# A change to a kernel

A Trainium2 kernel in raw Bass. Each change is traced through the code before it is run; then its result is given, and at the end why.

## The inputs

From the reference program:

~~~python
kernel_name = 'mk_dlrm_tower_d1_rec_r8_42e1bf'
~~~

The reference program's inputs, by name, type and shape:

~~~text
r_dense_t: float32 [2048, 256]
ids: int32 [2048, 26]
tbl_0: float32 [1250, 64]
tbl_1: float32 [12500, 64]
tbl_2: float32 [1000, 64]
tbl_3: float32 [1250, 64]
tbl_4: float32 [12500, 64]
tbl_5: float32 [1000, 64]
tbl_6: float32 [1000, 64]
tbl_7: float32 [125000, 64]
tbl_8: float32 [125000, 64]
tbl_9: float32 [12500, 64]
tbl_10: float32 [1250, 64]
tbl_11: float32 [125000, 64]
tbl_12: float32 [1250, 64]
tbl_13: float32 [12500, 64]
tbl_14: float32 [1000, 64]
tbl_15: float32 [1000, 64]
tbl_16: float32 [1250, 64]
tbl_17: float32 [12500, 64]
tbl_18: float32 [12500, 64]
tbl_19: float32 [1000, 64]
tbl_20: float32 [1250, 64]
tbl_21: float32 [1250, 64]
tbl_22: float32 [1000, 64]
tbl_23: float32 [1250, 64]
tbl_24: float32 [1000, 64]
tbl_25: float32 [1250, 64]
W_top1: float32 [768, 512]
b_top1: float32 [512]
W_top2: float32 [512, 256]
b_top2: float32 [256]
W_top3: float32 [256, 1]
L0_rec_Wd: float32 [128, 256]
L0_rec_gd: float32 [128]
L0_rec_bd: float32 [128]
L0_rec_Ws: float32 [128, 64]
L0_rec_gs: float32 [128]
L0_rec_bs: float32 [128]
L0_rec_Wsi: float32 [32, 26]
L0_rec_gsi: float32 [32]
L0_rec_bsi: float32 [32]
L0_rec_Wl: float32 [512, 528]
L0_rec_gl: float32 [512]
L0_rec_bl: float32 [512]
~~~

## The kernel

This version passes the check below. Parts that the changes do not touch are left out, as marked.

~~~python
import concourse.bass as bass
from concourse import mybir
from contextlib import ExitStack
F32 = mybir.dt.float32
I32 = mybir.dt.int32
ALU = mybir.AluOpType
ACT = mybir.ActivationFunctionType
AX = mybir.AxisListType
B, DENSE, NF, D, E, P = 2048, 256, 26, 64, 128, 32
MAXD, DIMS = 512, 384
H1, H2 = 512, 256
EPS = 1e-5
BLK = 128
NBLK = B // BLK
STEPS = 4
ROWS = 128
FULL = 4
# ... lines 18 to 20 left out
UNITS = REG // 2
COLS = 1 + UNITS * (FULL + 1)
SPS = 2 * COLS
# ... lines 24 to 26 left out
SQ = 4
TC = P + 2
NS = NBLK * STEPS
SIDE = 2 * P + 2
# ... lines 31 to 33 left out
KT = 5
KL = ZROWS - 128 * (KT - 1)
ZK = DIMS // 128
DK = DENSE // 128
DMA = 16
# ... lines 39 to 56 left out
def dlrm_kernel(nc, dense_t, ids, row_base, tables, ws_t, gs, bs, wsi_t, wd_t, gd, bd, wl_pairs,
                g_of_p, g_of_q, b_of_p, b_of_q, is_p, is_q, identity, gl, bl, w1, b1, w2, b2, w3, out):
    ctx = ExitStack()
    def sb(name, shape, dt=F32):
        return ctx.enter_context(nc.sbuf_tensor(name, shape, dt))
    def pb(name, shape):
        return ctx.enter_context(nc.psum_tensor(name, shape, F32))
    def sem(name):
        return ctx.enter_context(nc.semaphore(name))
    with ctx:
        ident = sb("ident", [128, 128])
        feature_id = sb("feature_id", [ROWS, NBLK * BGA], I32)
        rows = [sb(f"rows{k}", [ROWS, GATHERS[k]], I32) for k in range(STEPS)]
        base = sb("base", [ROWS, GA], I32)
        wc = sb("wc", [2 * D, E])
        wcg = sb("wcg", [2 * D, E])
        wc_e = sb("wc_e", [E, 2 * D])
        gram_w = sb("gram_w", [2 * D, 2 * D])
        NPROJ = FULL + 1 + STEPS * (1 + UNITS)
        proj = sb("proj", [ROWS, NPROJ, P])
        proj_mean = sb("proj_mean", [ROWS, NPROJ])
        gs_b = sb("gs_b", [2 * D, E])
        bs_b = sb("bs_b", [NF, E])
        y_bias = sb("y_bias", [E, P])
        wd = sb("wd", [128, DK, E])
        wd_mean = sb("wd_mean", [128, DK])
# ... lines 83 to 90 stand in the diff
        bp = sb("bp", [128, KT])
        bq = sb("bq", [128, KT])
        isp = sb("isp", [128, KT, P])
        isq = sb("isq", [128, KT, P])
        coef = sb("coef", [128, 4, KT])
        fold = sb("fold", [128, KT, SIDE])
        fold_q = sb("fold_q", [128, KT, P])
        w1_s = sb("w1_s", [128, ZK + DK, H1])
        gl_c = sb("gl_c", [128, ZK])
        bl_c = sb("bl_c", [128, ZK])
        b1_c = sb("b1_c", [128, H1 // 128])
        b1_f = sb("b1_f", [128, H1 // 128])
        w2_s = sb("w2_s", [128, H1 // 128, H2])
        b2_c = sb("b2_c", [128, H2 // 128])
        w3_s = sb("w3_s", [128, H2 // 128])
        emb = [sb(f"emb{k}", [ROWS, GATHERS[k], D]) for k in range(STEPS)]
        emb_t = [sb(f"emb_t{i}", [2 * D, GA // 2 * ROWS]) for i in range(2)]
        quad = sb("quad", [ROWS, GA, D])
        var = sb("var", [ROWS, GA])
        eps = sb("eps", [128, 1])
        std = sb("std", [ROWS, GA])
        rstd = sb("rstd", [ROWS, GA])
        emb_r = [sb(f"emb_r{i}", [ROWS, REG, D]) for i in range(2)]
        emb_s = sb("emb_s", [ROWS, 2, D])
        mix = [sb(f"mix{i}", [2 * D, COLS * P]) for i in range(2)]
        y = sb("y", [E, SPS, P])
        ysq = sb("ysq", [E, SPS, P])
        yvar = sb("yvar", [E, SPS])
        ystd = sb("ystd", [E, SPS])
        yrstd = sb("yrstd", [E, SPS])
# ... lines 121 to 130 stand in the diff
        zc = sb("zc", [BLK, ZROWS])
        zk = sb("zk", [128, KT, BLK])
        stats = sb("stats", [BLK, 6])
        mv = sb("mv", [BLK, 2])
        zstd = sb("zstd", [BLK, 1])
        zrstd = sb("zrstd", [BLK, 1])
        zshift = sb("zshift", [BLK, 1])
        z = sb("z", [BLK, DIMS])
# ... lines 139 to 145 stand in the diff
        ps_y = pb("ps_y", [128, 1024])
        ps_z = pb("ps_z", [128, 512])
        ps_a = pb("ps_a", [128, 512])
# ... lines 149 to 156 stand in the diff
        mlp_w_in = sem("mlp_w_in")
        dense_x_in = sem("dense_x_in")
        dense_h_in = sem("dense_h_in")
        gathered = [sem(f"gathered{k}") for k in range(STEPS)]
        out_done = sem("out_done")
        prep_dve = sem("prep_dve")
        prep_pe = sem("prep_pe")
        prep_act = sem("prep_act")
# ... lines 165 to 181 left out
        yrstd_ready = sem("yrstd_ready")
        v_ready = sem("v_ready")
        gram_psum = sem("gram_psum")
# ... lines 185 to 194 stand in the diff
        zt_ready = sem("zt_ready")
        zc_ready = sem("zc_ready")
        zk_psum = sem("zk_psum")
# ... lines 198 to 207 left out
        h1_psum = sem("h1_psum")
        h1_ready = sem("h1_ready")
        h2_psum = sem("h2_psum")
# ... lines 211 to 219 stand in the diff
        def blocks(engine, body):
            body(0, True, False)
            body(1, False, False)
            with engine.Fori(2, NBLK - 1) as b:
                body(b, False, False)
            body(NBLK - 1, False, True)
        block = ctx.enter_context(nc.Block())
        @block.sync
# ... lines 228 to 244 stand in the diff
            def body(b, first, last):
                if first:
                    dense_for_x(1)
                if not last:
# ... lines 249 to 265 stand in the diff
            def body(b, first, last):
                for k in range(STEPS):
                    n, at = GATHERS[k], sum(GATHERS[:k])
                    if not first:
                        pool.wait_ge(gathered[k], n * DMA * b)
                    pool.tensor_tensor(rows[k][:, :], feature_id[:, bass.ds(b * BGA + at, n)],
                                       base[:, 0:n], ALU.add).then_inc(rows_ready, 1)
                    if not first and k == 0:
                        pool.wait_ge(special_ready, b)
                    elif not first:
# ... lines 276 to 278 left out
                    for g in range(n):
                        pool.indirect_dma_start(
                            out=emb[k][:, g, :], out_offset=None, in_=tables,
                            in_offset=bass.IndirectOffsetOnAxis(ap=rows[k][:, g:g + 1], axis=0),
                        ).then_inc(gathered[k], DMA)
# ... lines 284 to 300 stand in the diff
                n = GATHERS[k] // 2 * ROWS
                nc.scalar.copy(emb_t[par][:, 0:n], ps_t[:, 0:n]).then_inc(emb_t_ready, 1)
            def copy_mix(s, par):
                act.wait_ge(mix_psum, s + 1)
                wait(act, y_psum, 2 * s - 2)
                nc.scalar.copy(mix[par][:, :], ps_m[:, :]).then_inc(mix_ready, 1)
            def std_emb(s, k):
                act.wait_ge(var_ready, s + 1)
                wait(act, rstd_ready, s)
                n = GATHERS[k]
                nc.scalar.activation(std[:, 0:n], var[:, 0:n], ACT.Sqrt, bias=eps[:, 0:1],
                                     scale=1.0 / E).then_inc(std_ready, 1)
            def std_y(s):
                act.wait_ge(yvar_ready, s + 1)
                wait(act, yrstd_ready, s)
# ... lines 316 to 324 stand in the diff
                nc.scalar.activation(zstd[:, :], mv[:, 1:2], ACT.Sqrt, bias=eps[:, 0:1]).then_inc(zstd_ready, 1)
            def square_y(s, h):
                act.wait_ge(y_ready, 2 * s + 1 + h)
                if h == 0:
                    wait(act, yvar_ready, s)
                c = slice(h * SPS // 2, (h + 1) * SPS // 2)
                nc.scalar.activation(ysq[:, c, :], y[:, c, :], ACT.Square).then_inc(ysq_ready, 1)
            def copy_gram(s, b, k):
                act.wait_ge(gram_psum, s + 1)
                if k == 0:
                    wait(act, zc_ready, b)
                src = ps_z[:, 0:SPS // SQ * TC].rearrange("p (g q) -> p q g", q=TC)
# ... lines 337 to 344 stand in the diff
                nc.scalar.copy(zk[:, 0:4, :], ps_a[:, :].rearrange("p (t s) -> p t s", t=4))
                nc.scalar.copy(zk[0:KL, KT - 1, :], ps_b[0:KL, 0:BLK]).then_inc(zk_ready, 1)
            def normalise_z(b):
                act.wait_ge(zshift_ready, b + 1)
                wait(act, z_t_psum, b)
                nc.scalar.activation(z[:, :], ps_a[:, 0:DIMS], ACT.Identity, bias=zshift[:, 0:1],
                                     scale=zrstd[:, 0:1]).then_inc(z_ready, 1)
            def copy_z_t(b):
                act.wait_ge(z_t_psum, b + 1)
                wait(act, h1_psum, b)
                nc.scalar.copy(z_t[:, :, :], ps_b[:, 0:DIMS].rearrange("p (t s) -> p t s", t=ZK)).then_inc(z_t_ready, 1)
            def relu_h1(b):
                act.wait_ge(h1_psum, b + 1)
                wait(act, h2_psum, b)
                for m in range(H1 // 128):
                    last = nc.scalar.activation(h1[:, m, :], ps_a[:, m * BLK:(m + 1) * BLK], ACT.Relu,
                                                bias=b1_f[:, m:m + 1])
# ... lines 362 to 367 stand in the diff
                                                bias=b2_c[:, m:m + 1])
# ... lines 369 to 396 stand in the diff
                            copy_emb_t(i + 3, (k + 3) % STEPS, (k + 1) % 2)
                        copy_mix(i + 1, (k + 1) % 2)
                        if not first:
                            copy_zk(b - 1)
                    if not (last and k >= 2):
                        std_emb(i + 2, (k + 2) % STEPS)
                    if k == 0:
                        if b2:
                            relu_h2(b - 2)
# ... lines 406 to 411 stand in the diff
                    if k != 3:
                        std_y(i)
                    if k != 1 and not (last and k == 3):
                        copy_mix(i + 1, (k + 1) % 2)
                    if k == 0:
                        if b2:
# ... lines 418 to 420 left out
                    if k == 2 and not first:
                        std_z(b - 1)
                    if k > 0:
                        copy_gram(i - 1, b, k - 1)
                    elif not first:
# ... lines 426 to 435 stand in the diff
            copy_gram(NS - 1, b, STEPS - 1)
            relu_h2(b - 1)
# ... lines 438 to 441 left out
            copy_z_t(b)
# ... lines 443 to 446 left out
        def _(dve):
            def quad_form(s, k):
                dve.wait_ge(q_psum, s + 1)
                wait(dve, var_ready, s)
                n = GATHERS[k]
                nc.vector.tensor_tensor(quad[:, 0:n, :], ps_q[:, 0:n * D].rearrange("r (g d) -> r g d", d=D),
                                        emb[k][:, :, :], ALU.mult).then_inc(quad_ready, 1)
            def sum_quad(s, k):
                wait(dve, std_ready, s)
                dve.wait_ge(quad_ready, s + 1)
                n = GATHERS[k]
                nc.vector.tensor_reduce(var[:, 0:n], quad[:, 0:n, :], AX.X, ALU.add).then_inc(var_ready, 1)
            def scale_emb(s, b, k, par):
# ... lines 460 to 464 left out
                wait(dve, mix_psum, s - 1)
                dve.wait_ge(rstd_ready, s + 1)
                nc.vector.tensor_tensor(emb_r[par][:, :, :], emb[k][:, 0:REG, :],
                                        rstd[:, 0:REG].unsqueeze(2).to_broadcast([ROWS, REG, D]),
                                        ALU.mult).then_inc(emb_r_ready, 1)
            def scale_special(b):
                dve.wait_ge(rstd_ready, 4 * b + 1)
                wait(dve, mix_psum, 4 * b)
                nc.vector.tensor_tensor(emb_s[:, :, :], emb[0][:, REG:GA, :],
                                        rstd[:, REG:GA].unsqueeze(2).to_broadcast([ROWS, GA - REG, D]),
                                        ALU.mult).then_inc(special_ready, 1)
            def bias_y(s, h):
                if h == 0:
                    wait(dve, v_ready, s)
# ... lines 479 to 481 left out
                nc.vector.tensor_tensor(y[:, h * n:(h + 1) * n, :], src,
                                        y_bias[:, :].unsqueeze(1).to_broadcast([E, n, P]),
                                        ALU.add).then_inc(y_ready, 1)
            def sum_squares(s):
                dve.wait_ge(ysq_ready, 2 * s + 2)
                nc.vector.tensor_reduce(yvar[:, :], ysq[:, :, :], AX.X, ALU.add).then_inc(yvar_ready, 1)
            def normalise_y(s, b, k, par):
                wait(dve, gram_psum, s - 1)
                dve.wait_ge(x_ready, b + 1)
                xk = x[:, :].rearrange("e (j k g) -> e k g j", j=SQ, k=STEPS)[:, k]
                nc.vector.tensor_copy(v[par][:, :, P].rearrange("e (g j) -> e g j", j=SQ), xk)
# ... lines 493 to 495 left out
                nc.vector.tensor_tensor(v[par][:, :, 0:P], y[:, :, :],
                                        yrstd[:, :].unsqueeze(2).to_broadcast([E, SPS, P]),
                                        ALU.mult).then_inc(v_ready, 1)
            def scale_x(b):
# ... lines 500 to 511 stand in the diff
                nc.vector.tensor_copy(zc[:, SIDE_END - 2:SIDE_END - 1], ps_sum).then_inc(sumx_ready, 1)
            def transpose_gram(b):
                dve.wait_ge(gram_ready, 4 * b + 4)
                wait(dve, zc_ready, b)
                nc.vector.transpose(zt[:, :], gram[:, 0:P, :].rearrange("p q g -> p (q g)")).then_inc(zt_ready, 1)
                wait(dve, zk_psum, b)
# ... lines 518 to 523 left out
            def stats_z(b):
                dve.wait_ge(z_psum, b + 1)
                nc.vector.bn_stats(stats[:, :], ps_a[:, :]).then_inc(stats_ready, 1)
# ... lines 527 to 529 left out
            def shift_z(b):
                dve.wait_ge(zstd_ready, b + 1)
                wait(dve, z_ready, b)
                nc.vector.reciprocal(zrstd[:, :], zstd[:, :]).then_inc(zrstd_ready, 1)
                dve.wait_ge(zrstd_ready, b + 1)
                nc.vector.tensor_scalar(zshift[:, :], zrstd[:, :], mv[:, 0:1], -1.0, ALU.mult,
                                        ALU.mult).then_inc(zshift_ready, 1)
            done = [0]
            def link(instruction):
                done[0] += 1
# ... lines 540 to 546 stand in the diff
            nc.vector.memset(zc[:, SIDE_END - 1:SIDE_END], 1.0)
            nc.vector.memset(v[0][:, :, P + 1], 1.0)
# ... lines 549 to 555 stand in the diff
            assert done[0] == DVE_WC
            link(nc.vector.tensor_tensor(wcg[:, :], wc[:, :], gs_b[:, :], ALU.mult))
            dve.wait_ge(prep_pe, PE_GRAM)
# ... lines 559 to 564 stand in the diff
                                         proj_mean[:, :].unsqueeze(2).to_broadcast([ROWS, NPROJ, P]), ALU.subtract))
            assert done[0] == DVE_PROJ
            dve.wait_ge(x_w_in, 3 * DMA)
            link(nc.vector.tensor_reduce(wd_mean[:, :], wd[:, :, :], AX.X, ALU.add))
            link(nc.vector.scalar_tensor_tensor(
                wd[:, :, :], wd_mean[:, :].unsqueeze(2).to_broadcast([128, DK, E]), -1.0 / E, wd[:, :, :],
                ALU.mult, ALU.add))
            assert done[0] == DVE_WD
            quad_form(0, 0)
# ... lines 574 to 585 stand in the diff
            def fold_norm_over_p():
                dve.wait_ge(wl_in, 7 * DMA)
                a = coef[:, :, :]
                nc.vector.tensor_tensor(a[:, 0], bq[:, :], gp[:, :], ALU.mult)
                nc.vector.tensor_tensor(a[:, 1], bp[:, :], gq[:, :], ALU.mult)
                nc.vector.tensor_tensor(a[:, 2], gp[:, :], gq[:, :], ALU.mult)
                link(nc.vector.tensor_tensor(a[:, 3], bp[:, :], bq[:, :], ALU.mult))
                link(nc.vector.tensor_tensor(fold_q[:, :, :], isq[:, :, :],
                                             a[:, 1].unsqueeze(2).to_broadcast([128, KT, P]), ALU.mult))
                link(nc.vector.tensor_tensor(fold[:, :, P:2 * P], isp[:, :, :],
                                             a[:, 0].unsqueeze(2).to_broadcast([128, KT, P]), ALU.mult))
                link(nc.vector.tensor_tensor(fold[:, :, P:2 * P], fold[:, :, P:2 * P], fold_q[:, :, :], ALU.add))
                nc.vector.tensor_scalar(fold[:, :, SIDE - 1], a[:, 3], float(E), None, ALU.mult)
# ... lines 599 to 617 stand in the diff
                    i = 4 * b + k
                    bias_y(i, 0)
                    bias_y(i, 1)
                    if not (last and k >= 2):
                        sum_quad(i + 2, (k + 2) % STEPS)
                    if k == 2:
                        copy_sumx(b)
# ... lines 625 to 630 stand in the diff
                    if k == 0 and not last:
                        scale_x(b + 1)
                    if k == 2 and not first:
                        shift_z(b - 1)
                    if k == 3 and not last:
# ... lines 636 to 651 stand in the diff
            shift_z(NBLK - 1)
        @block.tensor
        def _(pe):
            mm = nc.tensor.matmul
            def transpose_emb(s, b, k):
                pe.wait_ge(gathered[k], GATHERS[k] * DMA * (b + 1))
                wait(pe, emb_t_ready, s)
                for t in range(GATHERS[k] // 2):
                    last = nc.tensor.transpose(ps_t[:, t * ROWS:(t + 1) * ROWS],
                                               emb[k][:, 2 * t:2 * t + 2, :].rearrange("r g d -> r (g d)"),
                                               ident[:, :])
                last.then_inc(emb_t_psum, 1)
            def apply_gram_w(s, k, par):
                pe.wait_ge(emb_t_ready, s + 1)
                wait(pe, quad_ready, s)
# ... lines 667 to 670 left out
            def project(s, b, k, par):
                pe.wait_ge(emb_r_ready, s + 1)
                pe.wait_ge(special_ready, b + 1)
                wait(pe, mix_ready, s)
# ... lines 675 to 680 left out
                first = FULL + 1 + k * (1 + UNITS)
# ... lines 682 to 685 left out
            def expand(s, par):
                pe.wait_ge(mix_ready, s + 1)
                for h in range(2):
                    wait(pe, y_ready, 2 * s - 1 + h)
                    mm(ps_y[:, h * 512:(h + 1) * 512], wcg[h * D:(h + 1) * D, :], mix[par][h * D:(h + 1) * D, :],
                       start=True, stop=True).then_inc(y_psum, 1)
            def gram_v(s, par):
                pe.wait_ge(v_ready, s + 1)
                wait(pe, gram_ready, s)
                for g in range(SPS // SQ):
                    for j in range(SQ):
                        m = SQ * g + j
                        last = mm(ps_z[32 * j:32 * j + 32, g * TC:(g + 1) * TC], v[par][:, m, 0:P],
                                  v[par][:, m, :], start=True, stop=True)
                last.then_inc(gram_psum, 1)
            def project_x(b):
                pe.wait_ge(dense_x_in, DMA * (b + 1))
# ... lines 703 to 719 stand in the diff
                nc.tensor.transpose(ps_b[0:KL, 0:BLK], zc[:, 128 * (KT - 1):ZROWS], ident[:, :]).then_inc(zk_psum, 1)
            def z_first(b):
                pe.wait_ge(zk_ready, b + 1)
                for t in range(3):
                    mm(ps_a[:, :], zk[:, t, :], wl[:, t, :], start=(t == 0), stop=False)
            def z_second(b):
                for t in range(3, KT):
                    rows = 128 if t < KT - 1 else KL
                    last = mm(ps_a[:, :], zk[0:rows, t, :], wl[0:rows, t, :], start=False, stop=(t == KT - 1))
                last.then_inc(z_psum, 1)
            def transpose_z(b, x_blocks):
                pe.wait_ge(z_ready, b + 1)
                pe.wait_ge(sumx_ready, x_blocks)
                for t in range(ZK):
                    last = nc.tensor.transpose(ps_b[:, t * BLK:(t + 1) * BLK], z[:, t * 128:(t + 1) * 128], ident[:, :])
                last.then_inc(z_t_psum, 1)
            def top1(b, half):
                if half == 0:
                    pe.wait_ge(z_t_ready, b + 1)
                    pe.wait_ge(dense_h_in, DMA * (b + 1))
                for m in range(half * 2, half * 2 + 2):
                    for kt in range(ZK + DK):
                        rhs = z_t[:, kt, :] if kt < ZK else dense_h[:, kt - ZK, :]
                        last = mm(ps_a[:, m * BLK:(m + 1) * BLK], w1_s[:, kt, m * 128:(m + 1) * 128], rhs,
                                  start=(kt == 0), stop=(kt == ZK + DK - 1))
                if half == 1:
                    last.then_inc(h1_psum, 1)
            def top2(b):
                pe.wait_ge(h1_ready, b + 1)
                n = H1 // 128
                for m in range(H2 // 128):
                    for kt in range(n):
                        last = mm(ps_a[:, m * BLK:(m + 1) * BLK], w2_s[:, kt, m * 128:(m + 1) * 128], h1[:, kt, :],
                                  start=(kt == 0), stop=(kt == n - 1))
                last.then_inc(h2_psum, 1)
            def top3(b):
# ... lines 756 to 772 stand in the diff
            pe.wait_ge(prep_dve, DVE_WC)
            nc.tensor.transpose(ps_a[:, 0:2 * D], wc[:, :], ident[:, :]).then_inc(prep_pe, 1)
            pe.wait_ge(prep_act, ACT_WCE)
# ... lines 776 to 788 stand in the diff
            pe.wait_ge(prep_dve, DVE_YBIAS)
            def body(b, first, last):
                b2 = not isinstance(b, int) or b >= 2
                for k in range(STEPS):
                    i = 4 * b + k
                    expand(i, k % 2)
                    if k == 0:
                        if b2:
                            top2(b - 2)
                        if not last:
# ... lines 799 to 834 stand in the diff
            b = NBLK - 1
            gram_v(NS - 1, (NS - 1) % 2)
            top2(b - 1)
            top3(b - 1)
            transpose_z_pairs(b, NBLK)
            z_first(b)
            z_second(b)
            transpose_z(b, NBLK)
            top1(b, 0)
            top1(b, 1)
            top2(b)
            top3(b)
def kernel(**inputs):
    import numpy as np
# ... lines 849 to 854 left out
    wl = f("L0_rec_Wl")
    gsi, bsi = f("L0_rec_gsi"), f("L0_rec_bsi")
    wl_pairs = np.zeros((128, KT, MAXD), wl.dtype)
    of_p = np.zeros((128, KT), np.int64)
    of_q = np.zeros((128, KT), np.int64)
    is_p = np.zeros((128, KT, P), np.float32)
    is_q = np.zeros((128, KT, P), np.float32)
    b_of_p, b_of_q = np.zeros((2, 128, KT), bsi.dtype)
# ... lines 863 to 866 left out
        b_of_p[r, t], b_of_q[r, t] = bsi[p], bsi[q]
        is_p[r, t, p] = is_q[r, t, q] = 1.0
# ... lines 869 to 885 left out
    wsi_t = f("L0_rec_Wsi").T
    proj = np.zeros((ROWS, FULL + 1 + STEPS * (1 + UNITS), P), wsi_t.dtype)
    for k in range(STEPS):
        for h in range(2):
            first = SPS * k + COLS * h
# ... lines 891 to 906 left out
    w1 = f("W_top1")
    arrays = {
# ... lines 909 to 916 left out
        "wd_t": k_tiles(f("L0_rec_Wd").T),
# ... lines 918 to 921 left out
        "g_of_q": gsi[of_q],
        "b_of_p": b_of_p,
        "b_of_q": b_of_q,
        "is_p": is_p,
        "is_q": is_q,
        "identity": np.eye(128, dtype=np.float32),
        "gl": columns(f("L0_rec_gl")[:DIMS]),
        "bl": columns(f("L0_rec_bl")[:DIMS]),
        "w1": k_tiles(np.concatenate([w1[:DIMS], w1[MAXD:]], axis=0)),
        "b1": columns(f("b_top1")),
        "w2": k_tiles(f("W_top2")),
        "b2": columns(f("b_top2")),
        "w3": columns(f("W_top3").reshape(-1)),
    }
# ... lines 936 to 942 stand in the diff
~~~

## The check

Each version is built for the chip and then run in the instruction-level simulator with its race detector on. The run must end, and the outputs must be finite and agree with the reference within bounds. A version can fail by a data race, a semaphore race, a deadlock, NaN or inf, wrong values, a read of memory that it has not written, or a refusal by the build. The simulator fills memory that was never written with NaN and refuses most reads of bytes that still belong to an earlier tile.

## Change 1, to the kernel above

~~~diff
--- before.py
+++ after.py
@@ -83,8 +83,8 @@
         wc_mean = sb("wc_mean", [2 * D, 1])
         gd_c = sb("gd_c", [E, 1])
         bd_c = sb("bd_c", [E, 1])
-        mean_ones = sb("mean_ones", [E, E])
         ones = sb("ones", [E, 1])
+        table_warm = sb("table_warm", [128, 1])
         wl = sb("wl", [128, KT, MAXD])
         gp = sb("gp", [128, KT])
         gq = sb("gq", [128, KT])
@@ -121,10 +121,12 @@
         v = [sb(f"v{i}", [E, SPS, TC]) for i in range(2)]
         dense_x = sb("dense_x", [128, DK, BLK])
         dense_h = sb("dense_h", [128, DK, BLK])
-        xsq = sb("xsq", [E, BLK])
-        xstd = sb("xstd", [E, BLK])
-        xrstd = sb("xrstd", [E, BLK])
-        x_scaled = sb("x_scaled", [E, BLK])
+        xsq = sb("xsq", [BLK, E])
+        xvar = sb("xvar", [BLK, 1])
+        xstd = sb("xstd", [BLK, 1])
+        xrstd = sb("xrstd", [BLK, 1])
+        x_scaled = sb("x_scaled", [BLK, E])
+        x_next = sb("x_next", [E, BLK])
         x = sb("x", [E, BLK])
         gram = sb("gram", [128, TC, BLK // SQ])
         zt = sb("zt", [BLK, P * P])
@@ -139,7 +141,7 @@
         z_t = sb("z_t", [128, ZK, BLK])
         h1 = sb("h1", [128, H1 // 128, BLK])
         h2 = sb("h2", [128, H2 // 128, BLK])
-        score = sb("score", [1, BLK])
+        scores = sb("scores_sb", [BLK, NBLK])
         ps_t = pb("ps_t", [128, 512])
         ps_q = pb("ps_q", [128, 512])
         ps_m = pb("ps_m", [128, 512])
@@ -149,8 +151,10 @@
         ps_b = pb("ps_b", [128, 512])
         ps_sum = ps_b[:, 0:1]
         ps_x = ps_b[:, 384:512]
-        ps_xv = ps_b[:, 256:384]
+        ps_xt = ps_b[:, 256:384]
+        ps_score = ps_a[:, 256:257]
         ids_in = sem("ids_in")
+        ws_in = sem("ws_in")
         interaction_w_in = sem("interaction_w_in")
         x_w_in = sem("x_w_in")
         wl_in = sem("wl_in")
@@ -185,10 +189,11 @@
         gram_ready = sem("gram_ready")
         x_psum = sem("x_psum")
         xsq_ready = sem("xsq_ready")
-        xvar_psum = sem("xvar_psum")
         xstd_ready = sem("xstd_ready")
         xrstd_ready = sem("xrstd_ready")
         x_scaled_ready = sem("x_scaled_ready")
+        xt_psum = sem("xt_psum")
+        x_next_ready = sem("x_next_ready")
         x_ready = sem("x_ready")
         sumx_psum = sem("sumx_psum")
         sumx_ready = sem("sumx_ready")
@@ -211,9 +216,9 @@
         h2_ready = sem("h2_ready")
         score_psum = sem("score_psum")
         score_ready = sem("score_ready")
-        DVE_CONST, DVE_WC, DVE_GRAM, DVE_PROJ, DVE_WD, DVE_YBIAS, DVE_FOLD, DVE_B1, DVE_W1, DVE_WL = 1, 4, 6, 9, 11, 12, 17, 18, 19, 20
-        PE_WCE, PE_GRAM, PE_YBIAS, PE_B1, PE_FOLD = 1, 2, 3, 4, 5
-        ACT_WCE, ACT_FOLD = 1, 2
+        DVE_CONST, DVE_WC, DVE_GRAM, DVE_PROJ, DVE_WD, DVE_YBIAS, DVE_FOLD, DVE_B1, DVE_W1 = 1, 4, 6, 9, 11, 12, 17, 18, 19
+        PE_WCE, PE_GRAM, PE_YBIAS, PE_FOLD, PE_B1 = 1, 2, 3, 4, 5
+        ACT_WCE, ACT_WL, ACT_FOLD = 1, 2, 3
         def wait(engine, semaphore, count):
             if not isinstance(count, int) or count > 0:
                 engine.wait_ge(semaphore, count)
@@ -228,17 +233,16 @@
         def _(sp):
             sp.dma_start(feature_id[:, :], ids).then_inc(ids_in, DMA)
             sp.dma_start(base[:, :], row_base).then_inc(ids_in, DMA)
+            sp.dma_start(proj[:, :, :], wsi_t).then_inc(interaction_w_in, DMA)
+            sp.dma_start(bs_b[:, :], bs.partition_broadcast(NF)).then_inc(interaction_w_in, DMA)
             sp.dma_start(dense_x[:, :, :], dense_t[:, :, 0:BLK]).then_inc(dense_x_in, DMA)
-            sp.dma_start(wd[:, :, :], wd_t).then_inc(x_w_in, DMA)
             sp.dma_start(gd_c[:, :], gd).then_inc(x_w_in, DMA)
             sp.dma_start(bd_c[:, :], bd).then_inc(x_w_in, DMA)
-            sp.dma_start(w1_s[:, :, :], w1).then_inc(mlp_w_in, DMA)
-            sp.dma_start(w2_s[:, :, :], w2).then_inc(mlp_w_in, DMA)
-            sp.dma_start(w3_s[:, :], w3).then_inc(mlp_w_in, DMA)
-            sp.dma_start(gl_c[:, :], gl).then_inc(mlp_w_in, DMA)
-            sp.dma_start(bl_c[:, :], bl).then_inc(mlp_w_in, DMA)
-            sp.dma_start(b1_c[:, :], b1).then_inc(mlp_w_in, DMA)
-            sp.dma_start(b2_c[:, :], b2).then_inc(mlp_w_in, DMA)
+            sp.dma_start(wl[:, :, :], wl_pairs).then_inc(wl_in, DMA)
+            for tile, source in ((gp, g_of_p), (gq, g_of_q), (bp, b_of_p), (bq, b_of_q)):
+                sp.dma_start(tile[:, :], source).then_inc(wl_in, DMA)
+            sp.dma_start(isp[:, :, :], is_p).then_inc(wl_in, DMA)
+            sp.dma_start(isq[:, :, :], is_q).then_inc(wl_in, DMA)
             def dense_for_x(b):
                 sp.wait_ge(x_psum, b)
                 sp.dma_start(dense_x[:, :, :], dense_t[:, :, bass.ds(b * BLK, BLK)]).then_inc(dense_x_in, DMA)
@@ -249,17 +253,14 @@
                     dense_for_x(b + 2)
                 wait(sp, h1_psum, b)
                 sp.dma_start(dense_h[:, :, :], dense_t[:, :, bass.ds(b * BLK, BLK)]).then_inc(dense_h_in, DMA)
-                if not first:
-                    sp.wait_ge(score_ready, b)
-                    sp.dma_start(out[:, bass.ds((b - 1) * BLK, BLK)], score[:, :]).then_inc(out_done, DMA)
             body(0, True, False)
             with sp.Fori(1, NBLK - 2) as b:
                 body(b, False, False)
             body(NBLK - 2, False, True)
             body(NBLK - 1, False, True)
             sp.wait_ge(score_ready, NBLK)
-            sp.dma_start(out[:, (NBLK - 1) * BLK:B], score[:, :]).then_inc(out_done, DMA)
-            sp.wait_ge(out_done, DMA * NBLK)
+            sp.dma_start(out, scores[:, :]).then_inc(out_done, DMA)
+            sp.wait_ge(out_done, DMA)
         @block.gpsimd
         def _(pool):
             pool.wait_ge(ids_in, 2 * DMA)
@@ -284,17 +285,13 @@
             blocks(pool, body)
         @block.scalar
         def _(act):
-            act.dma_start(wc[0:D, :], ws_t).then_inc(interaction_w_in, DMA)
-            act.dma_start(wc[D:2 * D, :], ws_t).then_inc(interaction_w_in, DMA)
-            act.dma_start(ident[:, :], identity).then_inc(interaction_w_in, DMA)
-            act.dma_start(gs_b[:, :], gs.partition_broadcast(2 * D)).then_inc(interaction_w_in, DMA)
-            act.dma_start(bs_b[:, :], bs.partition_broadcast(NF)).then_inc(interaction_w_in, DMA)
-            act.dma_start(proj[:, :, :], wsi_t).then_inc(interaction_w_in, DMA)
-            act.dma_start(wl[:, :, :], wl_pairs).then_inc(wl_in, DMA)
-            for tile, source in ((gp, g_of_p), (gq, g_of_q), (bp, b_of_p), (bq, b_of_q)):
-                act.dma_start(tile[:, :], source).then_inc(wl_in, DMA)
-            act.dma_start(isp[:, :, :], is_p).then_inc(wl_in, DMA)
-            act.dma_start(isq[:, :, :], is_q).then_inc(wl_in, DMA)
+            act.dma_start(wc[0:D, :], ws_t).then_inc(ws_in, DMA)
+            act.dma_start(wc[D:2 * D, :], ws_t).then_inc(ws_in, DMA)
+            act.dma_start(ident[:, :], identity).then_inc(ws_in, DMA)
+            act.dma_start(gs_b[:, :], gs.partition_broadcast(2 * D)).then_inc(ws_in, DMA)
+            act.dma_start(wd[:, :, :], wd_t).then_inc(x_w_in, DMA)
+            act.wait_ge(prep_dve, DVE_CONST)
+            nc.scalar.activation(table_warm[:, :], eps[:, 0:1], ACT.Sqrt)
             def copy_emb_t(s, k, par):
                 act.wait_ge(emb_t_psum, s + 1)
                 wait(act, q_psum, s - 1)
@@ -316,9 +313,16 @@
                 nc.scalar.activation(ystd[:, :], yvar[:, :], ACT.Sqrt, bias=eps[:, 0:1],
                                      scale=1.0 / P).then_inc(ystd_ready, 1)
             def std_x(b):
-                act.wait_ge(xvar_psum, b + 1)
+                act.wait_ge(xsq_ready, b + 1)
                 wait(act, xrstd_ready, b)
-                nc.scalar.activation(xstd[:, :], ps_xv, ACT.Sqrt, bias=eps[:, 0:1]).then_inc(xstd_ready, 1)
+                nc.scalar.activation(xstd[:, :], xvar[:, :], ACT.Sqrt, bias=eps[:, 0:1],
+                                     scale=1.0 / E).then_inc(xstd_ready, 1)
+            def gain_x(b):
+                act.wait_ge(xt_psum, b + 1)
+                act.wait_ge(x_w_in, 3 * DMA)
+                wait(act, x_ready, b)
+                nc.scalar.activation(x_next[:, :], ps_xt, ACT.Identity, bias=bd_c[:, 0:1],
+                                     scale=gd_c[:, 0:1]).then_inc(x_next_ready, 1)
             def std_z(b):
                 act.wait_ge(mv_ready, b + 1)
                 wait(act, zrstd_ready, b)
@@ -337,8 +341,8 @@
                 nc.scalar.copy(gram[:, :, k * (SPS // SQ):(k + 1) * (SPS // SQ)], src).then_inc(gram_ready, 1)
             def square_x(b):
                 act.wait_ge(x_psum, b + 1)
-                wait(act, xvar_psum, b)
-                nc.scalar.activation(xsq[:, :], ps_x, ACT.Square).then_inc(xsq_ready, 1)
+                wait(act, xstd_ready, b)
+                nc.scalar.activation(xsq[:, :], ps_x, ACT.Square, accum_out=xvar[:, :]).then_inc(xsq_ready, 1)
             def copy_zk(b):
                 act.wait_ge(zk_psum, b + 1)
                 wait(act, z_psum, b)
@@ -362,6 +366,8 @@
                 last.then_inc(h1_ready, 1)
             def relu_h2(b):
                 act.wait_ge(h2_psum, b + 1)
+                if isinstance(b, int) and b == 0:
+                    act.wait_ge(mlp_w_in, 7 * DMA)
                 wait(act, score_psum, b)
                 for m in range(H2 // 128):
                     last = nc.scalar.activation(h2[:, m, :], ps_a[:, m * BLK:(m + 1) * BLK], ACT.Relu,
@@ -369,28 +375,41 @@
                 last.then_inc(h2_ready, 1)
             def copy_score(b):
                 act.wait_ge(score_psum, b + 1)
-                wait(act, out_done, DMA * b)
-                nc.scalar.copy(score[:, :], ps_a[0:1, 256:384]).then_inc(score_ready, 1)
+                nc.scalar.copy(scores[:, bass.ds(b, 1)], ps_score).then_inc(score_ready, 1)
+            def scale_wl(first_tile, end):
+                act.wait_ge(prep_pe, PE_FOLD)
+                act.wait_ge(prep_dve, DVE_FOLD)
+                for t in range(first_tile, end):
+                    last = nc.scalar.activation(wl[:, t, :], wl[:, t, :], ACT.Identity, scale=coef[:, 2, t:t + 1])
+                if end == KT:
+                    last.then_inc(prep_act, 1)
             act.wait_ge(prep_pe, PE_WCE)
             nc.scalar.copy(wc_e[:, :], ps_a[:, 0:2 * D]).then_inc(prep_act, 1)
+            act.dma_start(w1_s[:, :, :], w1).then_inc(mlp_w_in, DMA)
+            act.dma_start(w2_s[:, :, :], w2).then_inc(mlp_w_in, DMA)
+            act.dma_start(w3_s[:, :], w3).then_inc(mlp_w_in, DMA)
+            act.dma_start(gl_c[:, :], gl).then_inc(mlp_w_in, DMA)
+            act.dma_start(bl_c[:, :], bl).then_inc(mlp_w_in, DMA)
+            act.dma_start(b1_c[:, :], b1).then_inc(mlp_w_in, DMA)
+            act.dma_start(b2_c[:, :], b2).then_inc(mlp_w_in, DMA)
+            copy_emb_t(0, 0, 0)
             square_x(0)
-            copy_emb_t(0, 0, 0)
             copy_emb_t(1, 1, 1)
             std_emb(0, 0)
             std_x(0)
+            gain_x(0)
             copy_mix(0, 0)
             copy_emb_t(2, 2, 0)
             std_emb(1, 1)
-            act.wait_ge(mlp_w_in, 7 * DMA)
             def body(b, first, last):
                 b2 = not isinstance(b, int) or b >= 2
                 for k in range(STEPS):
                     i = 4 * b + k
                     if k == 0 and b2:
                         relu_h1(b - 2)
+                    if k == 1 and not last:
+                        gain_x(b + 1)
                     square_y(i, 0)
-                    if k == 3 and not first:
-                        copy_z_t(b - 1)
                     square_y(i, 1)
                     if k == 1:
                         if not last:
@@ -406,6 +425,8 @@
                         if not last:
                             square_x(b + 1)
                     if k == 3:
+                        if not first:
+                            copy_z_t(b - 1)
                         std_y(i)
                     if k != 1 and not (last and k >= 1):
                         copy_emb_t(i + 3, (k + 3) % STEPS, (k + 1) % 2)
@@ -426,10 +447,12 @@
                         copy_gram(i - 1, b - 1, STEPS - 1)
                     if k == 2 and not first:
                         normalise_z(b - 1)
-                if first:
-                    act.wait_ge(prep_pe, PE_FOLD)
-                    act.wait_ge(prep_dve, DVE_WL)
-                    nc.scalar.copy(wl[0:SIDE, KT - 1, :], ps_a[0:SIDE, :]).then_inc(prep_act, 1)
+                    if k == 2 and first:
+                        scale_wl(0, 3)
+                    if k == 3 and first:
+                        scale_wl(3, KT)
+                        act.wait_ge(prep_act, ACT_WL)
+                        nc.scalar.copy(wl[0:SIDE, KT - 1, :], ps_a[0:SIDE, :]).then_inc(prep_act, 1)
             blocks(act, body)
             b = NBLK - 1
             relu_h1(b - 1)
@@ -500,12 +523,13 @@
                 dve.wait_ge(xstd_ready, b + 1)
                 nc.vector.reciprocal(xrstd[:, :], xstd[:, :]).then_inc(xrstd_ready, 1)
                 dve.wait_ge(xrstd_ready, b + 1)
-                nc.vector.tensor_tensor(x_scaled[:, :], ps_x, xrstd[:, :], ALU.mult).then_inc(x_scaled_ready, 1)
+                wait(dve, xt_psum, b)
+                nc.vector.tensor_scalar(x_scaled[:, :], ps_x, xrstd[:, 0:1], None,
+                                        ALU.mult).then_inc(x_scaled_ready, 1)
             def finish_x(b):
-                dve.wait_ge(x_scaled_ready, b + 1)
+                dve.wait_ge(x_next_ready, b + 1)
                 wait(dve, sumx_psum, b)
-                nc.vector.tensor_scalar(x[:, :], x_scaled[:, :], gd_c[:, 0:1], bd_c[:, 0:1],
-                                        ALU.mult, ALU.add).then_inc(x_ready, 1)
+                nc.vector.tensor_copy(x[:, :], x_next[:, :]).then_inc(x_ready, 1)
             def copy_sumx(b):
                 dve.wait_ge(sumx_psum, b + 1)
                 wait(dve, zk_psum, b)
@@ -540,7 +564,6 @@
                 instruction.then_inc(prep_dve, 1)
                 dve.wait_ge(prep_dve, done[0])
             nc.vector.memset(gram_w[:, :], 0.0)
-            nc.vector.memset(mean_ones[:, :], 1.0 / E)
             nc.vector.memset(ones[:, :], 1.0)
             nc.vector.memset(eps[:, :], EPS)
             nc.vector.memset(zc[:, SIDE_AT - 1:SIDE_AT], 0.0)
@@ -549,7 +572,7 @@
             nc.vector.memset(v[1][:, :, P + 1], 1.0)
             link(nc.vector.memset(fold[:, :, :], 0.0))
             assert done[0] == DVE_CONST
-            dve.wait_ge(interaction_w_in, 6 * DMA)
+            dve.wait_ge(ws_in, 4 * DMA)
             link(nc.vector.tensor_reduce(wc_mean[:, :], wc[:, :], AX.X, ALU.add))
             link(nc.vector.tensor_scalar(wc_mean[:, :], wc_mean[:, :], 1.0 / E, None, ALU.mult))
             link(nc.vector.tensor_scalar(wc[:, :], wc[:, :], wc_mean[:, 0:1], None, ALU.subtract))
@@ -559,6 +582,7 @@
             nc.vector.tensor_copy(gram_w[0:D, 0:D], ps_a[0:D, 0:D])
             link(nc.vector.tensor_copy(gram_w[D:2 * D, D:2 * D], ps_a[D:2 * D, D:2 * D]))
             assert done[0] == DVE_GRAM
+            dve.wait_ge(interaction_w_in, 2 * DMA)
             link(nc.vector.tensor_reduce(proj_mean[:, :], proj[:, :, :], AX.X, ALU.add))
             link(nc.vector.tensor_scalar(proj_mean[:, :], proj_mean[:, :], 1.0 / P, None, ALU.mult))
             link(nc.vector.tensor_tensor(proj[:, :, :], proj[:, :, :],
@@ -574,12 +598,12 @@
             sum_quad(0, 0)
             scale_emb(0, 0, 0, 0)
             scale_special(0)
+            scale_x(0)
             quad_form(1, 1)
             sum_quad(1, 1)
             dve.wait_ge(prep_pe, PE_YBIAS)
             link(nc.vector.tensor_copy(y_bias[:, :], ps_y[:, 0:P]))
             assert done[0] == DVE_YBIAS
-            scale_x(0)
             finish_x(0)
             scale_emb(1, 0, 1, 1)
             quad_form(2, 2)
@@ -599,19 +623,15 @@
                 nc.vector.tensor_copy(fold[0:P, KT - 1, SIDE - 2:SIDE - 1], bp[0:P, KT - 1:KT])
                 link(nc.vector.tensor_scalar(fold[0:P, KT - 1, 0:P], ident[0:P, 0:P], gp[0:P, KT - 1:KT], None, ALU.mult))
                 assert done[0] == DVE_FOLD
-            def fold_norm_over_z():
+            def add_bias_from_bl():
                 dve.wait_ge(prep_pe, PE_B1)
                 link(nc.vector.tensor_tensor(b1_f[:, :], ps_a[:, 0:H1 // 128], b1_c[:, :], ALU.add))
                 assert done[0] == DVE_B1
+            def scale_w1():
                 for kt in range(ZK - 1):
                     nc.vector.tensor_scalar(w1_s[:, kt, :], w1_s[:, kt, :], gl_c[:, kt:kt + 1], None, ALU.mult)
                 link(nc.vector.tensor_scalar(w1_s[:, ZK - 1, :], w1_s[:, ZK - 1, :], gl_c[:, ZK - 1:ZK], None, ALU.mult))
                 assert done[0] == DVE_W1
-            def scale_wl():
-                dve.wait_ge(prep_pe, PE_FOLD)
-                link(nc.vector.tensor_tensor(wl[:, :, :], wl[:, :, :],
-                                             coef[:, 2, :].unsqueeze(2).to_broadcast([128, KT, MAXD]), ALU.mult))
-                assert done[0] == DVE_WL
             def body(b, first, last):
                 b2 = not isinstance(b, int) or b >= 2
                 for k in range(STEPS):
@@ -625,6 +645,8 @@
                     sum_squares(i)
                     if not (last and k >= 2):
                         scale_emb(i + 2, b + (k + 2) // STEPS, (k + 2) % STEPS, k % 2)
+                    if k == 2 and not last:
+                        scale_special(b + 1)
                     if k == 2 and not first:
                         stats_z(b - 1)
                     normalise_y(i, b, k, k % 2)
@@ -636,16 +658,14 @@
                         finish_x(b + 1)
                     if not (last and k >= 1):
                         quad_form(i + 3, (k + 3) % STEPS)
-                    if k == 2 and not last:
-                        scale_special(b + 1)
                     if k == 0 and not first:
                         transpose_gram(b - 1)
                     if k == 0 and first:
                         fold_norm_over_p()
-                    if k == 1 and first:
-                        fold_norm_over_z()
-                    if k == 2 and first:
-                        scale_wl()
+                    if k == 0 and isinstance(b, int) and b == 1:
+                        add_bias_from_bl()
+                    if k == 1 and isinstance(b, int) and b == 1:
+                        scale_w1()
             blocks(dve, body)
             transpose_gram(NBLK - 1)
             stats_z(NBLK - 1)
@@ -703,17 +723,17 @@
                 wait(pe, x_scaled_ready, b)
                 wait(pe, z_t_ready, b - 2)
                 for kt in range(DK):
-                    last = mm(ps_x, wd[:, kt, :], dense_x[:, kt, :], start=(kt == 0), stop=(kt == DK - 1))
+                    last = mm(ps_x, dense_x[:, kt, :], wd[:, kt, :], start=(kt == 0), stop=(kt == DK - 1))
                 last.then_inc(x_psum, 1)
-            def variance_x(b):
-                pe.wait_ge(xsq_ready, b + 1)
-                mm(ps_xv, mean_ones[:, :], xsq[:, :], start=True, stop=True).then_inc(xvar_psum, 1)
+            def transpose_x(b):
+                pe.wait_ge(x_scaled_ready, b + 1)
+                nc.tensor.transpose(ps_xt, x_scaled[:, :], ident[:, :]).then_inc(xt_psum, 1)
             def sum_x(b):
                 pe.wait_ge(x_ready, b + 1)
                 mm(ps_sum, x[:, :], ones[:, :], start=True, stop=True).then_inc(sumx_psum, 1)
             def transpose_z_pairs(b, x_blocks):
                 pe.wait_ge(zc_ready, b + 1)
-                pe.wait_ge(x_scaled_ready, x_blocks)
+                pe.wait_ge(x_next_ready, x_blocks)
                 wait(pe, score_ready, b)
                 for t in range(KT - 1):
                     nc.tensor.transpose(ps_a[:, t * BLK:(t + 1) * BLK], zc[:, t * 128:(t + 1) * 128], ident[:, :])
@@ -756,17 +776,18 @@
                 pe.wait_ge(h2_ready, b + 1)
                 n = H2 // 128
                 for kt in range(n):
-                    last = mm(ps_a[0:1, 256:384], w3_s[:, kt:kt + 1], h2[:, kt, :], start=(kt == 0), stop=(kt == n - 1))
+                    last = mm(ps_score, h2[:, kt, :], w3_s[:, kt:kt + 1], start=(kt == 0), stop=(kt == n - 1))
                 last.then_inc(score_psum, 1)
             def bias_from_bl():
                 pe.wait_ge(mlp_w_in, 7 * DMA)
+                pe.wait_ge(prep_act, ACT_FOLD)
                 for m in range(H1 // 128):
                     for kt in range(ZK):
                         last = mm(ps_a[:, m:m + 1], w1_s[:, kt, m * 128:(m + 1) * 128], bl_c[:, kt:kt + 1],
                                   start=(kt == 0), stop=(kt == ZK - 1))
                 last.then_inc(prep_pe, 1)
             def fold_wl():
-                pe.wait_ge(prep_dve, DVE_B1)
+                pe.wait_ge(prep_dve, DVE_FOLD)
                 for t in range(KT):
                     last = mm(ps_a[0:SIDE, :], fold[:, t, :], wl[:, t, :], start=(t == 0), stop=(t == KT - 1))
                 last.then_inc(prep_pe, 1)
@@ -776,13 +797,13 @@
             mm(ps_a[:, 0:2 * D], wc_e[:, :], wc_e[:, :], start=True, stop=True).then_inc(prep_pe, 1)
             pe.wait_ge(prep_dve, DVE_PROJ)
             mm(ps_y[:, 0:P], bs_b[:, :], proj[0:NF, 0, :], start=True, stop=True).then_inc(prep_pe, 1)
+            transpose_emb(0, 0, 0)
             pe.wait_ge(prep_dve, DVE_WD)
             project_x(0)
-            transpose_emb(0, 0, 0)
             apply_gram_w(0, 0, 0)
             transpose_emb(1, 0, 1)
-            variance_x(0)
             apply_gram_w(1, 1, 1)
+            transpose_x(0)
             project(0, 0, 0, 0)
             transpose_emb(2, 0, 2)
             apply_gram_w(2, 2, 0)
@@ -799,36 +820,38 @@
                             project_x(b + 1)
                     if k == 2 and not first:
                         z_second(b - 1)
-                    if k == 3 and not first:
-                        transpose_z(b - 1, b + 1)
+                    if k == 1 and not last:
+                        transpose_x(b + 1)
                     if not (last and k >= 1):
                         transpose_emb(i + 3, b + (k + 3) // STEPS, (k + 3) % STEPS)
                     if not (last and k == 3):
                         project(i + 1, b + (k + 1) // STEPS, (k + 1) % STEPS, (k + 1) % 2)
-                    if k == 0:
-                        if b2:
-                            top3(b - 2)
-                        if not last:
-                            variance_x(b + 1)
+                    if k == 0 and b2:
+                        top3(b - 2)
+                    if k == 1 and isinstance(b, int) and b == 1:
+                        pe.wait_ge(prep_dve, DVE_B1)
                     if k == 1 and not first:
                         transpose_z_pairs(b - 1, NBLK if last else b + 2)
                     if k == 3 and not first:
-                        top1(b - 1, 0)
+                        transpose_z(b - 1, b + 1)
                     if not (first and k == 0):
                         gram_v(i - 1, (k + 1) % 2)
+                    if k == 3 and not first:
+                        if isinstance(b, int) and b == 1:
+                            pe.wait_ge(prep_dve, DVE_W1)
+                        top1(b - 1, 0)
                     if not (last and k >= 1):
                         apply_gram_w(i + 3, (k + 3) % STEPS, (k + 1) % 2)
                     if k == 1:
                         if not first:
                             if isinstance(b, int) and b == 1:
-                                pe.wait_ge(prep_dve, DVE_WL)
                                 pe.wait_ge(prep_act, ACT_FOLD)
                             z_first(b - 1)
                         sum_x(b)
                     if k == 1 and first:
+                        fold_wl()
+                    if k == 3 and first:
                         bias_from_bl()
-                    if k == 2 and first:
-                        fold_wl()
                     if k == 3 and not first:
                         top1(b - 1, 1)
             blocks(pe, body)
@@ -936,7 +959,7 @@
     nc = bacc.Bacc("TRN2", target_bir_lowering=False, num_devices=1)
     args = [nc.dram_tensor(f"in_{name}", a.shape, mybir.dt.from_np(a.dtype), kind="ExternalInput").ap()
             for name, a in arrays.items()]
-    out = nc.dram_tensor("scores", (1, B), F32, kind="ExternalOutput").ap()
+    out = nc.dram_tensor("scores", (BLK, NBLK), F32, kind="ExternalOutput").ap()
     dlrm_kernel(nc, *args, out)
     r = run_bass_kernel_spmd(nc, [{f"in_{name}": a for name, a in arrays.items()}], core_ids=[0])
-    return np.moveaxis(r.results[0]["scores"].reshape(NBLK, SQ, STEPS, SPS // SQ), 1, -1).reshape(B, 1)
+    return np.moveaxis(r.results[0]["scores"].T.reshape(NBLK, SQ, STEPS, SPS // SQ), 1, -1).reshape(B, 1)
~~~

### Trace

1. The hunks, in the order of the diff.
 - Buffers: `mean_ones` goes and `table_warm` comes. `xsq` becomes [BLK, E], `xstd`/`xrstd` become [BLK, 1], `x_scaled` becomes [BLK, E], and `xvar` [BLK, 1] and `x_next` are new. `score` becomes `scores` [BLK, NBLK].
 - PSUM: `ps_xt` takes the columns of `ps_xv` in `ps_b`; `ps_score` is column 256 of `ps_a`.
 - Semaphores: `ws_in`, `xt_psum` and `x_next_ready` are new, `xvar_psum` goes, and the prep constants are renumbered.
 - SP: input DMAs are regrouped and the per-block score DMA becomes one.
 - ACT: DMAs regrouped, table warm-up, `std_x`, new `gain_x`, `square_x` with `accum_out`, a guarded wait in `relu_h2`, `copy_score`, `scale_wl`, prologue and body order.
 - DVE: `scale_x`, `finish_x`, load waits, prologue order, earlier `scale_special`, split bias and w1 scaling.
 - PE: swapped `project_x` operands, `transpose_x`, `top3`, `bias_from_bl`/`fold_wl` order, body order.
 - Host: output shape and `.T`.

2. Load counts. `ws_in` gets wc twice, ident and gs_b, which is 4; the wait is `ws_in, 4 * DMA`. `interaction_w_in` gets proj and bs_b, 2. `x_w_in` gets gd and bd from SP and wd from ACT, 3. `wl_in` gets 1+4+2 = 7. `mlp_w_in` gets 7. All are full-count waits, so the multiples of 16 mean that everything landed. PE reads `ident` only after `DVE_WC`, which follows `ws_in`; it reads `bs_b` after `DVE_PROJ`, which follows `interaction_w_in`.

3. Does ACT read `b2_c` before it lands? The old `act.wait_ge(mlp_w_in, 7 * DMA)` is gone. The new one needs `isinstance(b, int) and b == 0`, yet `relu_h2(b - 2)` is first called in the Fori with a register, so it is never emitted for block 0. The other path: `relu_h2` waits on `h2_psum`, incremented by `top2` on PE, and PE ran `pe.wait_ge(mlp_w_in, 7 * DMA)` in `bias_from_bl` in body 0. The load is ordered through PE. DVE's `b1_c` and `gl_c` follow `prep_pe >= PE_B1`, after the same wait. The dead guard does no harm.

4. Prep numbering. DVE links reach 12 at y_bias; `fold_norm_over_p` links five, to 17, then B1 gives 18 and W1 19. PE: wc_e 1, gram 2, y bias 3, `fold_wl` 4 (body 0, k=1), `bias_from_bl` 5 (body 0, k=3). ACT: wc_e 1, end of `scale_wl(3, KT)` 2, side copy 3. All match.

5. Folding. `fold_wl` reads unscaled wl after `DVE_FOLD`. ACT's `scale_wl` waits on `PE_FOLD`, so it cannot overwrite wl early, and on `DVE_FOLD` for coef. The side copy waits on `ACT_WL`. `ps_a` holds the fold result from k=1 to ACT's k=3; the next PE write there is `bias_from_bl`, which waits on `ACT_FOLD`. After that `transpose_z_pairs(0, 3)` waits on `DVE_B1`. `w1_s` is scaled after `PE_B1`, so the bias matmul read the raw weights, and `top1(0, 0)` waits on `DVE_W1`. Sound.

6. The x arithmetic. `mm(ps_x, dense_x[:, kt, :], wd[:, kt, :])` gives [batch, E]. The free-axis sum of squares is `xvar`, scaled by 1/E in `std_x`. The per-partition `xrstd[:, 0:1]` multiplies each sample. The transpose restores [E, batch], and gd/bd are per partition there. The Trainium skill's ScalarE page gives `func(scale * in + bias)`, pointer operands and an accumulator output, so the operands are legal. `std_x` waits on `xsq_ready` before reading the accumulator output.

7. Reuse of x buffers. `x_scaled` is rewritten after `wait(dve, xt_psum, b)`; `x_next` after `wait(act, x_ready, b)`; x after `sumx_psum`; `xvar` after `xstd_ready`. Every new name is written before its first read.

8. Bank `ps_b`. The Trainium skill's PSUM page says two engines on one bank and quadrant collide even at disjoint columns, so every neighbour counts. Middle trip b=5 on PE: `project_x(6)` at k=0, `transpose_x(6)`, `transpose_z_pairs(4, 7)`, `sum_x(5)` at k=1, `transpose_z(4, 6)` at k=3.
 - `project_x(6)`: needs `x_scaled_ready` 6 and `z_t_ready` 4, so `copy_z_t(3)` is done. `copy_sumx(4)` was waited for by `transpose_z(3, 5)`, and `gain_x(5)` by `transpose_z_pairs(3, 6)`.
 - `transpose_x(6)`: after `scale_x(6)`, which is after `square_x(6)`.
 - The zk transpose: needs `x_next_ready` 7, so `gain_x(6)` is done.
 - `sum_x(5)`: after `z_first(4)`, which waited on `zk_ready`.
 - `transpose_z(4, 6)`: needs `sumx_ready` 6, so `copy_sumx(5)` is done.

9. First trips lack `transpose_z_pairs`. Can `project_x(1)` write while `gain_x(0)` reads? `expand(0)` precedes it on PE and waits `mix_ready` 1, from `copy_mix(0, 0)`, after `gain_x(0)` on ACT, whose queue the Trainium skill calls strict FIFO. Can `sum_x(0)` write while `gain_x(1)` reads? `apply_gram_w(4, ...)` precedes it and waits `emb_t_ready` 5, from `copy_emb_t(4)`, which ACT issues at k=1 after `gain_x(1)`. Both close. ACT and DVE reads never overlap either: `scale_x` follows the square, and `copy_sumx` follows `sum_x`.

10. Prologue cycle? ACT runs `copy_emb_t(0)`, `square_x(0)`, `copy_emb_t(1)`, `std_emb(0)`, `std_x(0)`, `gain_x(0)`. PE runs `transpose_emb(0)`, `project_x(0)`, `apply_gram_w(0)`, `transpose_emb(1)`, `apply_gram_w(1)`, `transpose_x(0)`. DVE runs `quad_form(0)` to `scale_special(0)`, then `scale_x(0)`. Each item needs only earlier items of the others; `finish_x(0)` waits on `gain_x(0)`, which waits on `transpose_x(0)`. No cycle.

11. Body cycles. At k=1 ACT stalls in `gain_x(b + 1)` on `transpose_x(b + 1)`, which needs `expand` (its `copy_mix` was at k=0) and DVE's `scale_x(b + 1)` of k=0. Neither needs ACT's k=1. At k=2 `scale_special(b + 1)` waits `mix_psum` 4b+4, from `project(4b + 3)` at PE k=2, which needs `scale_emb` and `copy_mix` from k=1. At k=3 `transpose_z` needs ACT's and DVE's k=2 work, then `copy_z_t` serves `top1`. In body 0, `bias_from_bl` is last in k=3, after everything ACT's k=3 needs. In body 1, `DVE_B1` comes at the end of DVE's k=0 and is waited for at PE k=1. The last body skips x work, and `transpose_z_pairs` uses NBLK.

12. Scores. `mm(ps_score, h2[:, kt, :], w3_s[:, kt:kt + 1])` gives [128, 1]. `transpose_z_pairs` still waits `score_ready` before reusing `ps_a`. Each block writes its own column, so dropping the `out_done` wait loses nothing. SP waits for `score_ready` NBLK, then sends one DMA and waits 16. The host's `.T` restores block-major order. The calls of `copy_score` stand in left-out lines.

13. Weighing. No fault was met. The riskiest new access is ACT's `gain_x` read of `ps_b` beside PE writes, closed by `pe.wait_ge(x_next_ready, x_blocks)` and, in block 0, by the `mix_ready` and `emb_t_ready` waits. Small doubt remains over the unseen lines and the indirect ordering of `b2_c`. A pass is forecast.

Verdict before the run: it passes the check (chance of passing: 87 in 100).

### Result

The version passed the check.

## Why change 1 passed

A near version failed with a data race:

~~~text
PsumBankConflict: PSUM bank conflict (core 0): PE WRITE(ps_a) and the earlier DVE READ(ps_a) both use PSUM bank 6, partitions 0-31, and nothing orders them: the earlier instruction is DVE instruction #109 and engine PE is only synchronized with DVE instructions through #108.
Prior Instruction I-1297 : DVE TensorTensor wait:S[prep_pe]>=5 out=[dt.float32@b1_f_set:[[4, 128], [1, 4]]] in=[dt.float32@ps_a_set:[[512, 128], [1, 4]], dt.float32@b1_c_set:[[4, 128], [1, 4]]] op=AluOpType.add  update:S[prep_dve]++1
[cut]
~~~

From that version to this one (the hunks that bear on the fault; 4 others are left out):

~~~diff
--- before.py
+++ after.py
@@ -217,7 +217,7 @@
         score_psum = sem("score_psum")
         score_ready = sem("score_ready")
-        DVE_CONST, DVE_WC, DVE_GRAM, DVE_PROJ, DVE_WD, DVE_YBIAS, DVE_FOLD, DVE_WL, DVE_B1, DVE_W1 = 1, 4, 6, 9, 11, 12, 17, 18, 19, 20
+        DVE_CONST, DVE_WC, DVE_GRAM, DVE_PROJ, DVE_WD, DVE_YBIAS, DVE_FOLD, DVE_B1, DVE_W1 = 1, 4, 6, 9, 11, 12, 17, 18, 19
         PE_WCE, PE_GRAM, PE_YBIAS, PE_FOLD, PE_B1 = 1, 2, 3, 4, 5
-        ACT_WCE, ACT_FOLD = 1, 2
+        ACT_WCE, ACT_WL, ACT_FOLD = 1, 2, 3
         def wait(engine, semaphore, count):
             if not isinstance(count, int) or count > 0:
@@ -658,8 +663,8 @@
                     if k == 0 and first:
                         fold_norm_over_p()
-                    if k == 2 and first:
-                        scale_wl()
                     if k == 0 and isinstance(b, int) and b == 1:
-                        fold_norm_over_z()
+                        add_bias_from_bl()
+                    if k == 1 and isinstance(b, int) and b == 1:
+                        scale_w1()
             blocks(dve, body)
             transpose_gram(NBLK - 1)
@@ -824,4 +829,6 @@
                     if k == 0 and b2:
                         top3(b - 2)
+                    if k == 1 and isinstance(b, int) and b == 1:
+                        pe.wait_ge(prep_dve, DVE_B1)
                     if k == 1 and not first:
                         transpose_z_pairs(b - 1, NBLK if last else b + 2)
@@ -839,5 +846,4 @@
                         if not first:
                             if isinstance(b, int) and b == 1:
-                                pe.wait_ge(prep_dve, DVE_WL)
                                 pe.wait_ge(prep_act, ACT_FOLD)
                             z_first(b - 1)
~~~

The easiest place to break was the hand-over of `ps_a` after `bias_from_bl`. PE writes the bias product there at k=3 of block 0. DVE reads it in `add_bias_from_bl` at k=0 of block 1. The next PE write to `ps_a` is `transpose_z_pairs(0, 3)` at k=1 of block 1. Its own waits, `zc_ready`, `x_next_ready` and `score_ready` (skipped for block 0), do not cover that read. The line that does is `pe.wait_ge(prep_dve, DVE_B1)` just before it.

The near version lacks that line. Its message names the DVE TensorTensor that writes `b1_f` from `ps_a`, waiting `prep_pe>=5`, and a PE write to `ps_a`, with PE synchronized only through DVE #108 while the read is #109. The PE instruction is cut from the message; it is likely the first transpose of `transpose_z_pairs`. The near version's only `prep_dve` wait in that part of PE, `DVE_WL` = 18, stood later, before `z_first`, and came before `DVE_B1` = 19 in the count.

The deciding rule is in the message and in the Trainium skill's PSUM page: two engines on one bank and quadrant must be ordered, whatever columns they touch.

The fold result in the same bank is kept by `pe.wait_ge(prep_act, ACT_FOLD)` in `bias_from_bl`.

On a chip. No chip run of this version is shown, and a pass in the simulator leaves that open.

The trace in hindsight. Step 5 decided it: it names `DVE_B1` before `transpose_z_pairs(0, 3)`, the very wait whose absence failed the near version. Step 13 ranks `gain_x` on `ps_b` as the riskiest access instead, and step 5 does not say that PE's write would otherwise race DVE's bias read.



Step 9 relies on the Trainium skill's strict FIFO for ScalarE; the `mix_ready` and `emb_t_ready` increments there come from later ACT instructions, and the simulator accepted that. Step 12 rests on left-out lines for the `copy_score` calls; the pass settles them for the simulator. It also settles, for the simulator, the doubt of step 13 over `b2_c`, whose ordering step 3 had already traced.

To carry over. When one-time preparation through a shared PSUM bank moves into the steady loop, find the next write to that bank by another engine and check that a wait before that write covers the last read, not a wait placed later or on a smaller count.
